# A change to a kernel

A Trainium2 kernel in raw Bass. Each change is traced through the code before it is run; then its result is given, and at the end why.

## The inputs

The reference program's inputs, by name, type and shape:

~~~text
x: float32 [32, 256, 256]
condB_t: float32 [32]
itok_B_34_63: int32 [32]
fside_Bx16xSxS_0: float32 [32, 16, 256, 256]
itok_B_0_7: int32 [32]
condB_dt: float32 [32]
mask_Bx1xSxS_bk0: bool [32, 1, 256, 256]
L0_cond_W1: float32 [128, 512]
L0_cond_b1: float32 [512]
L0_cond_W2: float32 [512, 512]
L0_cond_b2: float32 [512]
L0_cond_Wsc: float32 [512, 256]
L0_cond_bsc: float32 [256]
L0_cond_Wsh: float32 [512, 256]
L0_cond_bsh: float32 [256]
L0_cond_gamma: float32 [256, 256]
L0_cond_beta: float32 [256, 256]
L0_cond_W_in: float32 [256, 256]
L0_cond_b_in: float32 [256]
L0_cond_W_out: float32 [256, 256]
L0_cond_b_out: float32 [256]
L1_cond_W_ada: float32 [256, 512]
L1_cond_b_ada: float32 [512]
L1_cond_Wq: float32 [256, 256]
L1_cond_bq: float32 [256]
L1_cond_Wk: float32 [256, 256]
L1_cond_bk: float32 [256]
L1_cond_Wv: float32 [256, 256]
L1_cond_bv: float32 [256]
L1_cond_Wo: float32 [256, 256]
L1_cond_bo: float32 [256]
L1_cond_W1: float32 [256, 1024]
L1_cond_b1: float32 [1024]
L1_cond_W2: float32 [1024, 256]
L1_cond_b2: float32 [256]
L1_cond_g2: float32 [256]
L1_cond_beta2: float32 [256]
L2_cond_Wi: float32 [8, 256, 1024]
L2_cond_bi: float32 [8, 1024]
L2_cond_Wo: float32 [8, 1024, 256]
L2_cond_bo: float32 [8, 256]
L2_cond_gamma: float32 [8, 256]
L2_cond_beta: float32 [8, 256]
L3_cond_A_grid: float32 [2, 256, 256]
L3_cond_B_grid: float32 [3, 256, 256]
~~~

## The kernel

This version passes the check below. Parts that the changes do not touch are left out, as marked.

~~~python
import math
from contextlib import ExitStack
import concourse.bass as bass
import numpy as np
from concourse import mybir
BATCHES, SEQ, DIM, HEADS, FF, EXPERTS = 32, 256, 256, 16, 1024, 8
NOISE = 128
P = 128
HD = DIM // HEADS
CH = DIM // P
FC = FF // P
HEADS_PER_CHUNK = P // HD
HEADS_PER_GROUP = 4
GROUPS = HEADS // HEADS_PER_GROUP
RING = 3
BIAS_BUFFERS = 2
COEFS = K_MIXED, K_RIGHT, K_LEFT, K_ROW, K_MIDDLE, K_SECOND = range(6)
PARTS = 2
PV_LAG = 2
TWO_PI = 2.0 * math.pi
ROUND = 12582912.0
COND = 4 * CH
def stencil_matrices():
    first = np.zeros((SEQ, SEQ), np.float32)
    second = np.zeros((SEQ, SEQ), np.float32)
    for i in range(1, SEQ - 1):
        first[i, i - 1], first[i, i + 1] = -0.5, 0.5
        second[i, i - 1], second[i, i], second[i, i + 1] = 1.0, -2.0, 1.0
    first[0, :3] = (-1.5, 2.0, -0.5)
    first[-1, -3:] = (0.5, -2.0, 1.5)
    second[0, :4] = (2.0, -5.0, 4.0, -1.0)
    second[-1, -4:] = (-1.0, 4.0, -5.0, 2.0)
    return first, second
def build_program(nc, d, out):
    f32, f32r, i32, u8 = mybir.dt.float32, mybir.dt.float32r, mybir.dt.int32, mybir.dt.uint8
    ALU, ACT, AX = mybir.AluOpType, mybir.ActivationFunctionType, mybir.AxisListType
    PE_, DVE_ = nc.tensor, nc.vector
    ctx = ExitStack()
    with ctx:
        def sb(name, shape, dt=f32):
            return ctx.enter_context(nc.sbuf_tensor(name, [P] + shape, dt))
        def bank(name):
            return ctx.enter_context(nc.psum_tensor(name, [P, CH, DIM], f32))
        def sem(name):
            return ctx.enter_context(nc.semaphore(name))
# ... lines 46 to 63 left out
        expert = ctx.enter_context(nc.sbuf_tensor("expert", [1, BATCHES], i32))
# ... lines 65 to 68 left out
        NEG_HALF = 0
# ... lines 70 to 95 left out
        res = sb("res", [CH, DIM])
        S = [bank("S0"), bank("S1")]
        T = [bank("T0"), bank("T1")]
        C = bank("C")
        G = [bank("G0"), bank("G1")]
        F = bank("F")
        HIDDEN_BANKS = G[1], G[0], F
# ... lines 103 to 112 left out
        t_i = ctx.enter_context(nc.sbuf_tensor("t_i", [P, BATCHES], i32))
# ... lines 114 to 126 left out
        with nc.Block() as block:
            @block.sync
            def _(sp):
                sp.dma_start(cols[:, :], d["cols"]).then_inc(cond_loaded, 16)
                sp.dma_start(t_f[:, 0, :], d["condB_t"].rearrange("(a n) -> a n", a=1).to_broadcast([P, BATCHES])).then_inc(cond_loaded, 16)
                sp.dma_start(t_i[:, :], d["itok_B_34_63"].rearrange("(a n) -> a n", a=1).to_broadcast([P, BATCHES])).then_inc(cond_loaded, 16)
                sp.dma_start(dt_all[:, :], d["condB_dt"].rearrange("(a n) -> a n", a=1).to_broadcast([P, BATCHES])).then_inc(cond_loaded, 16)
                sp.dma_start(s_w1, d["L0_cond_W1"]).then_inc(cond_loaded, 16)
                sp.dma_start(s_select, d["select"]).then_inc(select_loaded, 16)
                for dst, name in stage_loads:
                    sp.dma_start(dst, d[name].rearrange("(c p) n -> p c n", p=P)).then_inc(cond_loaded, 16)
                for a in range(2):
                    sp.dma_start(grids[:, a, :, :], d["L3_cond_A_grid"][a, :, :].rearrange("(c p) n -> p c n", p=P)).then_inc(cond_loaded, 16)
                for a in range(3):
                    sp.dma_start(grids[:, 2 + a, :, :], d["L3_cond_B_grid"][a, :, :].rearrange("(c p) n -> p c n", p=P)).then_inc(cond_loaded, 16)
                sp.dma_start(w_q[:, :, :], d["L1_cond_Wq"].rearrange("(c p) n -> p c n", p=P)).then_inc(w_q_loaded, 16)
                for dst, name in weight_loads:
                    sp.dma_start(dst[:, :, :], d[name].rearrange("(c p) n -> p c n", p=P)).then_inc(weights_loaded, 16)
                for a, name in enumerate(("L0_cond_b_out", "L1_cond_bv", "L1_cond_bo", "L1_cond_b2")):
                    sp.dma_start(rows[:, a, :], d[name].rearrange("(a n) -> a n", a=1).to_broadcast([P, DIM])).then_inc(weights_loaded, 16)
                sp.dma_start(expert[:, :], d["itok_B_0_7"].rearrange("(a n) -> a n", a=1)).then_inc(expert_loaded, 16)
                sp.wait_ge(expert_loaded, 16)
                sp.wait_ge(weights_loaded, 16 * (len(weight_loads) + 4))
            @block.gpsimd
            def _(pool):
                pool.memset(ident[:, :], 0.0).then_inc(ident_zeroed, 1)
                pool.memset(mean_w[:, :], 1.0 / P).then_inc(tables_made, 1)
                pool.memset(consts[:, 0:4], -0.5).then_inc(ex1_free, 1)
                pool.memset(consts[:, 4:8], -0.5).then_inc(ex2_free, 1)
                pool.memset(consts[:, 8:16], -0.5).then_inc(ex_small_free, 1)
                pool.memset(edge_coef[:, :, :, :, :], 0.0).then_inc(edges_cleared, 1)
                pool.memset(v_band[:, :, :].bitcast(f32), 0.0).then_inc(band_cleared, 1)
                pool.wait_ge(ident_zeroed, 1)
                pool.affine_select(out=ident[:, :], in_=ident[:, :], compare_op=ALU.not_equal, fill=1.0,
                                   base=0, pattern=[[-1, P]], channel_multiplier=1).then_inc(tables_made, 1)
            @block.vector
            def _(dve):
# ... lines 164 to 204 left out
                for c in range(4):
                    dve.tensor_scalar(cond_all[:, :, c], F[:, 0, c * BATCHES:(c + 1) * BATCHES], cols[:, C_BSC + c:C_BSC + c + 1], 0.5, ALU.add, ALU.mult)
                for c in range(4):
                    dve.tensor_scalar(cond_all[:, :, 4 + c], F[:, 1, c * BATCHES:(c + 1) * BATCHES], cols[:, C_ADA + c:C_ADA + c + 1],
                                      1.0 if c < 2 else 0.0, ALU.add, ALU.add)
                dve.wait_ge(w_q_loaded, 16)
                dve.tensor_scalar(w_q[:, :, :], w_q[:, :, :], -1.0 / math.sqrt(HD), None, ALU.mult)
# ... lines 212 to 219 left out
                dve.drain()
                dve.tensor_tensor(out=coef[:, K_RIGHT, :, :], in0=prod[:, 1, :, :], in1=prod[:, 0, :, :], op=ALU.subtract)
                dve.tensor_tensor(out=coef[:, K_LEFT, :, :], in0=prod[:, 1, :, :], in1=prod[:, 0, :, :], op=ALU.add)
                N = DIM
# ... lines 224 to 236 left out
            def _(act):
                act.wait_ge(angles_ready, 1)
                act.activation(emb[:, 0:3, :], ang[:, 12:15, :], ACT.Sin).then_inc(sines_ready, 1)
                act.wait_ge(select_loaded, 16)
                act.activation(select[:, :, :, :].rearrange("p a i n -> p (a i n)"), s_select, ACT.Copy)
                act.wait_ge(silu_half, 1)
                act.activation(emb[:, 5:7, :], emb[:, 3:5, :], ACT.Tanh).then_inc(silu_tanh, 1)
                act.wait_ge(silu_half, 2)
                act.activation(hid[:, 4:8, :], hid[:, 0:4, :], ACT.Tanh).then_inc(silu_tanh, 1)
            @block.tensor
            def _(pe):
                pe.wait_ge(cond_loaded, 16 * 14)
                pe.wait_ge(emb_ready, 1)
                for c in range(4):
                    last = pe.matmul(G[0][:, 0, c * BATCHES:(c + 1) * BATCHES], s_w1[:, c * P:(c + 1) * P], emb[:, 0, :], start=True, stop=True)
                last.then_inc(mlp_mm, 1)
                for c in range(4):
                    for k in range(2):
                        pe.matmul(F[:, 1, c * BATCHES:(c + 1) * BATCHES], s_ada[:, k, c * P:(c + 1) * P], emb[:, 1 + k, :], start=k == 0, stop=k == 1)
                pe.wait_ge(mlp_act, 1)
                for c in range(4):
                    for k in range(4):
                        last = pe.matmul(G[1][:, 0, c * BATCHES:(c + 1) * BATCHES], s_w2[:, k, c * P:(c + 1) * P], hid[:, 8 + k, :], start=k == 0, stop=k == 3)
                last.then_inc(mlp_mm, 1)
                pe.wait_ge(mlp_act, 2)
                for w, base in ((s_wsc, 0), (s_wsh, 2)):
                    for c in range(2):
                        for k in range(4):
                            last = pe.matmul(F[:, 0, (base + c) * BATCHES:(base + c + 1) * BATCHES], w[:, k, c * P:(c + 1) * P], hid[:, 12 + k, :], start=k == 0, stop=k == 3)
                last.then_inc(mlp_mm, 1)
        xT_loaded, x_loaded, mask_loaded = sem("xT_loaded"), sem("x_loaded"), sem("mask_loaded")
        bias_loaded = [sem(f"bias_loaded{g}") for g in range(GROUPS)]
        ex1_loaded, ex2_loaded, ex_rows_loaded, ex_cols_loaded = (sem(n) for n in ("ex1_loaded", "ex2_loaded", "ex_rows_loaded", "ex_cols_loaded"))
        xT_free, x_free, mask_free = sem("xT_free"), sem("x_free"), sem("mask_free")
        bias_free = [sem(f"bias_free{g}") for g in range(GROUPS)]
        stored = sem("stored")
        momentsA1_ready, momentsA2_ready, act1_ready, act2_ready, xn_ready, xn2_ready, x3_ready = (sem(n) for n in (
            "momentsA1_ready", "momentsA2_ready", "act1_ready", "act2_ready", "xn_ready", "xn2_ready", "x3_ready"))
        q_parts_ready, k_parts_ready, v_read, v_band_ready, k_stacked, probsT_ready, attnT_ready, expert_read = (sem(n) for n in (
            "q_parts_ready", "k_parts_ready", "v_read", "v_band_ready", "k_stacked", "probsT_ready", "attnT_ready", "expert_read"))
        probs_ready, field_read, stats_read = sem("probs_ready"), sem("field_read"), sem("stats_read")
        hT_ready, ff1_ready, x1T_ready, x3T_ready, q_stacked, ex_hidden_ready = (sem(n) for n in (
            "hT_ready", "ff1_ready", "x1T_ready", "x3T_ready", "q_stacked", "ex_hidden_ready"))
        stats1_done, stats2_done, proj_done, mm2_done, ff2_done, v_done = (sem(n) for n in (
            "stats1_done", "stats2_done", "proj_done", "mm2_done", "ff2_done", "v_done"))
        scores_done, k_select_done, attnT_done, ex2_done, stencil_done = (sem(n) for n in (
            "scores_done", "k_select_done", "attnT_done", "ex2_done", "stencil_done"))
        probsT_done, mm1_done, hT_done, ff1_done, x1T_done, x3T_done, qk_done, q_select_done, ex1_done = (sem(n) for n in (
            "probsT_done", "mm1_done", "hT_done", "ff1_done", "x1T_done", "x3T_done", "qk_done", "q_select_done", "ex1_done"))
        half_ready, tanh_ready, h1_ready, logits_ready, res_ready = (sem(n) for n in (
            "half_ready", "tanh_ready", "h1_ready", "logits_ready", "res_ready"))
        qk_high_ready, probsT_high_ready, v_band_free, v_high_ready, exp_done = (sem(n) for n in (
            "qk_high_ready", "probsT_high_ready", "v_band_free", "v_high_ready", "exp_done"))
        varA_ready, rstdA_ready, varB_ready, rstdB_ready, varY_ready, rstdY_ready, x_bias_ready, x2_bias_ready = (sem(n) for n in (
            "varA_ready", "rstdA_ready", "varB_ready", "rstdB_ready", "varY_ready", "rstdY_ready", "x_bias_ready", "x2_bias_ready"))
        bias_masked, x3_for_bias, x3_bias_ready, y_ready, f_ready, edges_ready, terms_ready = (sem(n) for n in (
            "bias_masked", "x3_for_bias", "x3_bias_ready", "y_ready", "f_ready", "edges_ready", "terms_ready"))
        inner_ready, x1T_kept = sem("inner_ready"), sem("x1T_kept")
        AHEAD = 2
        LATER = HEADS - AHEAD
        def settle(eng, counts):
            for s, n in counts:
                eng.sem_inc(s, -n)
        def sync_body(sp, front, attention, tail):
            used = []
            def reuse(s):
                sp.wait_ge(s, 1)
                used.append(s)
            def chunked(src, b):
                return d[src][bass.ds(b, 1), :, :].rearrange("a (c p) n -> p (a c) n", p=P)
            def load_bias(b, g, free):
                if free is not None:
                    reuse(bias_free[free])
                src = d["fside"][bass.ds(b, 1), g, :, :].rearrange("a p (h c n) -> p (a h) c n", h=HEADS_PER_GROUP, c=CH)
                sp.dma_start(bias[:, g % BIAS_BUFFERS, :, :, :], src).then_inc(bias_loaded[g], 16)
            later = not (isinstance(front, int) and front == 0)
            if front is not None:
                if later:
                    reuse(xT_free)
                sp.dma_start(xT[:, :, :], chunked("xT", front)).then_inc(xT_loaded, 16)
                if later:
                    reuse(x_free)
                sp.dma_start(x[:, :, :], chunked("x", front)).then_inc(x_loaded, 16)
            if tail is not None:
                sp.wait_ge(expert_loaded, 16)
                e = sp.value_load(expert[0:1, bass.ds(tail, 1)], min_val=0, max_val=EXPERTS - 1)
                one = bass.ds(e, 1)
                reuse(ex1_free)
                sp.dma_start(w_ex1[:, :, :], d["L2_cond_Wi"][one, :, :].rearrange("a (c p) n -> p (a c) n", p=P)).then_inc(ex1_loaded, 16)
                reuse(ex_small_free)
                sp.dma_start(ex_cols[:, :], d["ex_bi"][one, :, :].rearrange("a p n -> p (a n)")).then_inc(ex_cols_loaded, 16)
                sp.dma_start(ex_rows[:, :, :].rearrange("p a n -> p (a n)"),
                             d["ex_rows"][one, :].to_broadcast([P, 3 * DIM])).then_inc(ex_rows_loaded, 16)
            if attention is not None:
                load_bias(attention, 2, 0)
            if tail is not None:
                reuse(ex2_free)
                sp.dma_start(w_ex2[:, :, :], d["L2_cond_Wo"][one, :, :].rearrange("a (c p) n -> p (a c) n", p=P)).then_inc(ex2_loaded, 16)
            if front is not None:
                if later:
                    reuse(mask_free)
                sp.dma_start(mask_u8[:, :, :], chunked("mask", front)).then_inc(mask_loaded, 16)
            if attention is not None:
                load_bias(attention, 3, 1)
            if front is not None:
                for g in range(BIAS_BUFFERS):
                    load_bias(front, g, g + 2 if attention is not None else None)
            if tail is not None:
                reuse(res_ready)
                sp.dma_start(out[bass.ds(tail, 1), :, :].rearrange("a (c p) n -> p (a c) n", p=P), res[:, :, :]).then_inc(stored, 16)
            if used:
                settle(sp, [(s, 1) for s in used])
        def transposes(pe, dst, src):
            for c in range(CH):
                for r in range(CH):
                    last = pe.transpose(dst[:, c, r * P:(r + 1) * P], src[:, r, c * P:(c + 1) * P], ident[:, :])
            return last
        def feature_major(pe, dst, w, srcT):
            for c in range(CH):
                for k in range(CH):
                    last = pe.matmul(dst[:, c, :], w[:, k, c * P:(c + 1) * P], srcT[:, k, :], start=k == 0, stop=k == CH - 1)
            return last
        def row_major(pe, dst, srcT, w, r, chunks):
            for k in range(chunks):
                last = pe.matmul(dst[:, r, :], srcT[:, k, r * P:(r + 1) * P], w[:, k, :], start=k == 0, stop=k == chunks - 1)
            return last
        def tensor_body(pe, front, attention, tail):
            def hidden_layer(w, srcT, done, read, groups):
                for j in groups:
                    if j == len(HIDDEN_BANKS):
                        pe.wait_ge(read, 1)
                    for u in range(CH):
                        c = CH * j + u
                        for k in range(CH):
                            last = pe.matmul(HIDDEN_BANKS[j % 3][:, u, :], w[:, k, c * P:(c + 1) * P], srcT[:, k, :], start=k == 0, stop=k == CH - 1)
                    last.then_inc(done, 1)
            def scores(h):
                part = P // 2 * (h % 2)
                for r in range(CH):
                    last = pe.matmul(S[h % 2][:, r, :], q_stack[part:part + P // 2, h // 2, r * P:(r + 1) * P],
                                     k_stack[part:part + P // 2, h // 2, :], start=True, stop=True)
                last.then_inc(scores_done, 1)
            def values(h):
                g, j = h // HEADS_PER_GROUP, h % HEADS_PER_GROUP
# ... lines 381 to 389 left out
                if j == HEADS_PER_GROUP - 1:
                    last.then_inc(attnT_done, 1)
            def stack(dst, parts, patterns, i):
                for c in range(CH):
                    for a in range(PARTS):
                        last = pe.matmul(dst[:, c, :], select[:, patterns[a], i, :], parts[:, a, c, :], start=a == 0, stop=a == 1)
                return last
            for h in range(HEADS):
                if h == HEADS - 2 and front:
                    settle(pe, [(s, 1) for s in (momentsA1_ready, act1_ready, momentsA2_ready, act2_ready, xn_ready, x1T_ready, q_parts_ready)] + [(stats_read, 2)])
                if h == HEADS - 2 and tail:
                    settle(pe, [(field_read, 1)] + [(s, 1) for s in (xn2_ready, hT_ready, x3_ready, x3T_ready)] + ([(expert_read, 1)] if front else [])
                           + [(ff1_ready, 4), (ex1_loaded, 16), (ex2_loaded, 16), (ex_hidden_ready, 4)])
                if attention:
                    pe.wait_ge(probs_ready, h + 1)
                    transposes(pe, T[h % 2], probs[:, h % RING, :, :]).then_inc(probsT_done, 1)
                    if h + AHEAD < HEADS:
                        scores(h + AHEAD)
                    if h >= PV_LAG:
                        values(h - PV_LAG)
# ... lines 410 to 412 left out
                if h == 1 and tail:
                    pe.wait_ge(field_read, 1)
                    pe.wait_ge(hT_ready, 1)
                    hidden_layer(w_ff1, hT, ff1_done, ff1_ready, (0, 1))
# ... lines 417 to 431 left out
                if h == 5 and tail:
                    row_major(pe, G[1], hidden, w_ff2, 1, FC).then_inc(ff2_done, 1)
                if h == 5 and front:
                    pe.wait_ge(momentsA2_ready, 1)
# ... lines 436 to 456 left out
                if h == 10 and tail:
                    row_major(pe, G[1], hidden, w_ex2, 1, FC).then_inc(ex2_done, 1)
                if h == 10 and front:
                    pe.wait_ge(xn_ready, 1)
# ... lines 461 to 477 left out
            if front:
                pe.wait_ge(k_parts_ready, 1)
                for i in range(4):
                    if i == 1:
                        pe.wait_ge(v_read, 1)
                    if i >= 2:
                        pe.wait_ge(k_stacked, i - 1)
                    stack((G[1], F)[i % 2], k_parts, (2, 3), i).then_inc(k_select_done, 1)
                    if i < 2:
                        pe.wait_ge(q_stacked, i + 1)
# ... lines 488 to 495 left out
            if attention:
                pe.wait_ge(attnT_ready, GROUPS)
                for r in range(CH):
                    for g in range(GROUPS):
                        last = pe.matmul(G[1][:, r, :], attnT[:, g, r * P:(r + 1) * P], w_o[:, g, :], start=g == 0, stop=g == GROUPS - 1)
                        if g == 0:
                            for c in range(CH):
                                pe.matmul(G[1][:, r, c * P:(c + 1) * P], x1T_kept_sb[:, c, r * P:(r + 1) * P], ident[:, :], start=False, stop=False)
                last.then_inc(proj_done, 1)
            if tail:
                pe.wait_ge(inner_ready, 1)
                for r in range(CH):
                    for k in range(CH):
                        pe.matmul(G[0][:, r, :], firstT[:, k, r * P:(r + 1) * P], diff[:, 0, k, :], start=k == 0, stop=False)
                        last = pe.matmul(G[0][:, r, :], secondT[:, k, r * P:(r + 1) * P], prod[:, 2, k, :], start=False, stop=k == CH - 1)
                last.then_inc(stencil_done, 1)
            if front:
                pe.wait_ge(v_band_ready, 1)
            counts = []
            if front:
# ... lines 516 to 520 left out
            settle(pe, counts)
        def v_places(r, part):
            lo = P - 32 + HD * part
            return v_band[:, r, :].rearrange("p (h x) -> p h x", x=P)[:, 0:HEADS, lo:lo + HD]
        def v_heads(src, r):
            return src[:, r, :].rearrange("p (h e) -> p h e", e=HD)
        def scalar_body(act, front, attention, tail):
            def affine(dst, src, scale, shift):
                for c in range(CH):
                    last = act.activation(dst[:, c, :], src[:, c, :], ACT.Identity,
                                          bias=shift[:, c:c + 1], scale=scale[:, c:c + 1] if scale is not None else 1.0)
                return last
            def softmax(h, k):
                for r in range(CH):
                    act.wait_ge(logits_ready, CH * k + r + 1)
                    p = probs[:, h % RING, r, :]
                    last = act.activation(p, p, ACT.Exp, scale=-1.0, bias=neg_max[:, h % 2, r, h:h + 1], accum_out=denom[:, r, h:h + 1])
                last.then_inc(exp_done, 1)
                if h % HEADS_PER_GROUP == HEADS_PER_GROUP - 1:
                    act.drain().then_inc(bias_free[h // HEADS_PER_GROUP], 1)
            def query_stack(i):
                act.wait_ge(q_select_done, i + 1)
                act.activation(q_stack[:, i::4, :], S[i % 2][:, :, :], ACT.Copy).then_inc(q_stacked, 1)
            def qk_high(parts, src, bias_cols, k):
                act.wait_ge(qk_done, k)
                affine(parts[:, 0, :, :], src, None, bias_cols).then_inc(qk_high_ready, 1)
            for h in range(HEADS):
# ... lines 548 to 551 left out
                if attention:
                    act.wait_ge(probsT_done, h + 1)
                    act.activation(probsT[:, 0, h % RING, :, :], T[h % 2][:, :, :], ACT.Copy).then_inc(probsT_high_ready, 1)
                if h == 0 and tail is not None:
                    act.wait_ge(hT_done, 1)
# ... lines 557 to 600 left out
            if front:
                query_stack(2)
                query_stack(3)
                for h in range(AHEAD):
                    softmax(h, (LATER if attention else 0) + h)
                act.wait_ge(v_band_free, 1)
                for r in range(CH):
                    last = act.activation(v_places(r, 0), v_heads(v, r), ACT.Copy)
                last.then_inc(v_high_ready, 1)
            heads = (LATER if attention else 0) + (AHEAD if front else 0)
            counts = [(logits_ready, CH * heads)] if front or attention else []
            if front:
                counts += [(q_select_done, 4), (v_band_free, 1)]
            elif attention:
                act.wait_ge(x1T_kept, 1)
                counts += [(x1T_kept, 1)]
            if attention:
                counts += [(probsT_done, HEADS)]
            settle(act, counts)
        def vector_body(dve, front, attention, tail, first_store):
            def layer_moments(src, s6, s2, var, eps):
                for r in range(CH):
                    dve.bn_stats(out=s6[:, r, :], in_=src[:, r, :])
                dve.drain()
                for r in range(CH):
                    dve.bn_aggr(out=s2[:, r, :], in_=s6[:, r, :])
                dve.drain()
                return dve.tensor_scalar(var[:, :], s2[:, :, 1], eps, None, ALU.add)
            def normalise(dst, src, s2, rstd):
                for r in range(CH):
                    last = dve.tensor_scalar(dst[:, r, :], src[:, r, :], s2[:, r, 0:1], rstd[:, r:r + 1], ALU.subtract, ALU.mult)
                return last
            def partition_moments(src, k):
                dve.bn_stats(out=stat6[:, 0, :], in_=src[:, :, :].rearrange("p c n -> p (c n)"))
                dve.drain()
                dve.bn_aggr(out=stat2[:, 0, :], in_=stat6[:, 0, :])
                dve.drain()
                dve.tensor_copy(stat4[:, 2 * k:2 * k + 1], stat2[:, 0, 0:1])
                dve.scalar_tensor_tensor(out=stat4[:, 2 * k + 1:2 * k + 2], in0=stat2[:, 0, 0:1], scalar=stat2[:, 0, 0:1], in1=stat2[:, 0, 1:2],
                                         op0=ALU.mult, op1=ALU.add)
                return dve.drain()
            def global_variance():
                dve.tensor_copy(stat2[:, 1, :], F[:, 0, 0:2]).then_inc(stats_read, 1)
                dve.drain()
                dve.scalar_tensor_tensor(out=varA[:, 1:2], in0=stat2[:, 1, 0:1], scalar=stat2[:, 1, 0:1], in1=stat2[:, 1, 1:2],
                                         op0=ALU.mult, op1=ALU.subtract)
                dve.drain()
                return dve.tensor_scalar(varA[:, 0:1], varA[:, 1:2], -1.0, 1e-5, ALU.mult, ALU.add)
            def silu_argument(src, free):
                ins = dve.scalar_tensor_tensor(out=h1[:, :, :], in0=src[:, :, :], scalar=stat2[:, 1, 0:1], in1=gammaT[:, :, :],
                                               op0=ALU.subtract, op1=ALU.mult)
                if free is not None:
                    ins.then_inc(free, 1)
                dve.drain()
                dve.scalar_tensor_tensor(out=h1[:, :, :], in0=h1[:, :, :], scalar=rstdA[:, 0:1], in1=betaT[:, :, :], op0=ALU.mult, op1=ALU.add)
                dve.drain()
                for c in range(CH):
                    last = dve.tensor_scalar(half_w[:, c, :], h1[:, c, :], cond[:, c:c + 1], cond[:, 2 + c:3 + c], ALU.mult, ALU.add)
                return last
            def silu_product():
                return dve.scalar_tensor_tensor(out=gate[:, :, :], in0=gate[:, :, :], scalar=1.0, in1=half_w[:, :, :], op0=ALU.add, op1=ALU.mult)
            def logits(h, k):
                dve.wait_ge(scores_done, k + 1)
                dve.wait_ge(bias_masked, k + 1)
                for r in range(CH):
                    dve.tensor_tensor_reduce(out=probs[:, h % RING, r, :], in0=S[h % 2][:, r, :],
                                             in1=bias[:, h // HEADS_PER_GROUP % BIAS_BUFFERS, h % HEADS_PER_GROUP, r, :], scale=1.0, scalar=3.0e38,
                                             op0=ALU.add, op1=ALU.min, accum_out=neg_max[:, h % 2, r, h:h + 1]).then_inc(logits_ready, 1)
            def softmax_division(h, k):
                dve.wait_ge(exp_done, k + 1)
                dve.reciprocal(inv[:, :, h:h + 1], denom[:, :, h:h + 1])
                dve.drain()
                for r in range(CH):
                    p = probs[:, h % RING, r, :]
                    last = dve.tensor_scalar(p, p, inv[:, r, h:h + 1], None, ALU.mult)
                last.then_inc(probs_ready, 1)
            def group_output(g):
                dve.wait_ge(attnT_done, g + 1)
                dve.tensor_copy(attnT[:, g, :], C[:, g % 2, :]).then_inc(attnT_ready, 1)
            def qk_low(parts, src, bias_cols, k):
                dve.wait_ge(qk_high_ready, k)
                for c in range(CH):
                    last = dve.scalar_tensor_tensor(out=parts[:, 1, c, :], in0=src[:, c, :], scalar=bias_cols[:, c:c + 1], in1=parts[:, 0, c, :],
                                                    op0=ALU.add, op1=ALU.subtract)
                return last
            for h in range(HEADS):
                if h == 0 and tail is not None:
                    dve.drain().then_inc(field_read, 1)
                if h == HEADS - 2 and front is not None:
                    settle(dve, [(xT_loaded, 16), (stats1_done, 1), (rstdA_ready, 3), (tanh_ready, 2), (h1_ready, 1), (stats2_done, 1), (mm2_done, 1),
                                 (x_bias_ready, 1), (qk_high_ready, 2), (v_done, 1)])
                if h == HEADS - 2 and tail is not None:
                    settle(dve, [(rstdY_ready, 1), (ff2_done, 1), (x2_bias_ready, 1), (ex2_done, 1), (x3_bias_ready, 1), (f_ready, 1)])
                if attention:
                    if h + AHEAD < HEADS:
                        logits(h + AHEAD, h)
                    dve.wait_ge(probsT_high_ready, h + 1)
                    dve.tensor_tensor(out=probsT[:, 1, h % RING, :, :], in0=T[h % 2][:, :, :], in1=probsT[:, 0, h % RING, :, :], op=ALU.subtract)\
                        .then_inc(probsT_ready, 1)
                    if h + AHEAD < HEADS:
                        softmax_division(h + AHEAD, h)
                    if h % HEADS_PER_GROUP == PV_LAG - 1 and h >= HEADS_PER_GROUP:
                        group_output(h // HEADS_PER_GROUP - 1)
                if h == 0 and front is not None:
                    dve.tensor_copy(cond[:, :], cond_all[:, bass.ds(front, 1), :].rearrange("p a n -> p (a n)"))
                    dve.wait_ge(xT_loaded, 16)
                    dve.bn_stats(out=stat6[:, 0, :], in_=xT[:, :, :].rearrange("p c n -> p (c n)"))
                    dve.drain()
# ... lines 709 to 726 left out
                if h == 5 and tail is not None:
                    dve.wait_ge(ff2_done, 1)
                    dve.wait_ge(x2_bias_ready, 1)
                    dve.tensor_tensor(out=x3[:, :, :], in0=G[1][:, :, :], in1=x2_bias[:, :, :], op=ALU.add).then_inc(x3_ready, 1)
                    dve.drain().then_inc(x3_for_bias, 1)
# ... lines 732 to 749 left out
                if h == 10 and tail is not None:
                    dve.wait_ge(ex2_done, 1)
                    dve.wait_ge(x3_bias_ready, 1)
                    dve.tensor_tensor(out=y[:, :, :], in0=G[1][:, :, :], in1=x3_bias[:, :, :], op=ALU.add).then_inc(ex2_free, 1)
                    d_ = dve.drain()
                    if front is not None:
                        d_.then_inc(expert_read, 1)
                    layer_moments(y, statB6, statB2, varB, 1e-12).then_inc(varY_ready, 1)
                if h == 11 and front is not None:
                    qk_low(q_parts, F, q_cols, 1).then_inc(q_parts_ready, 1)
                if h == 11 and tail is not None:
                    dve.wait_ge(rstdY_ready, 1)
                    normalise(y, y, statB2, rstdB).then_inc(y_ready, 1)
                if h == 12 and front is not None:
                    qk_low(k_parts, G[1], cols[:, C_BK:C_BK + CH], 2).then_inc(k_parts_ready, 1)
                if h == 13 and front is not None:
                    dve.wait_ge(v_done, 1)
                    dve.tensor_tensor(out=v[:, :, :], in0=F[:, :, :], in1=rows[:, B_V:B_V + 1, :].to_broadcast([P, CH, DIM]), op=ALU.add)\
                        .then_inc(v_read, 1)
                if h == 12 and tail is not None:
                    dve.wait_ge(f_ready, 1)
                    for a in range(2):
                        for side in range(2):
                            lo = (DIM - 4) * side
                            dve.tensor_tensor(out=edge[:, a, :, side, :], in0=f[:, :, lo:lo + 4], in1=edge_coef[:, a, :, side, :], op=ALU.mult)
                    dve.drain()
                    dst = diff[:, :, :, :].rearrange("p a c n -> p (a c) n")[:, :, 0:DIM:DIM - 1]
                    dve.tensor_reduce(out=dst, in_=edge[:, :, :, :, :].rearrange("p a c s j -> p (a c) s j"), axis=AX.X, op=ALU.add).then_inc(edges_ready, 1)
            if front is not None:
                for i in range(4):
                    dve.wait_ge(k_select_done, i + 1)
                    dve.tensor_copy(k_stack[:, i::4, :], (G[1], F)[i % 2][:, :, :]).then_inc(k_stacked, 1)
            if attention:
                group_output(GROUPS - 1)
            if front is not None:
                dve.drain().then_inc(v_band_free, 1)
                for h in range(AHEAD):
                    logits(h, (LATER if attention else 0) + h)
                for h in range(AHEAD):
                    softmax_division(h, (LATER if attention else 0) + h)
                if not attention:
                    dve.wait_ge(v_high_ready, 1)
                    for r in range(CH):
                        last = dve.tensor_tensor(out=v_places(r, 1), in0=v_heads(v, r), in1=v_places(r, 0), op=ALU.subtract)
                    last.then_inc(v_band_ready, 1)
            if attention:
                dve.wait_ge(proj_done, 1)
                dve.tensor_tensor(out=x2[:, :, :], in0=G[1][:, :, :], in1=rows[:, B_O:B_O + 1, :].to_broadcast([P, CH, DIM]), op=ALU.add)
                dve.drain()
                layer_moments(x2, statB6, statB2, varB, 1e-5).then_inc(varB_ready, 1)
                if front is not None:
                    dve.wait_ge(v_high_ready, 1)
                    for r in range(CH):
                        last = dve.tensor_tensor(out=v_places(r, 1), in0=v_heads(v, r), in1=v_places(r, 0), op=ALU.subtract)
                    last.then_inc(v_band_ready, 1)
            if attention:
                dve.wait_ge(rstdB_ready, 1)
                normalise(xn2, x2, statB2, rstdB).then_inc(xn2_ready, 1)
            if tail is not None:
                dve.tensor_copy(dt[:, :], dt_all[:, bass.ds(tail, 1)])
                dve.drain()
                dve.wait_ge(terms_ready, 1)
                dve.scalar_tensor_tensor(out=field[:, :, :], in0=diff[:, 1, :, :], scalar=dt[:, 0:1], in1=f[:, :, :], op0=ALU.mult, op1=ALU.add)
                dve.drain()
                dve.wait_ge(stencil_done, 1)
                if not first_store:
                    dve.wait_ge(stored, 16)
                dve.scalar_tensor_tensor(out=res[:, :, :], in0=G[0][:, :, :], scalar=dt[:, 0:1], in1=field[:, :, :], op0=ALU.mult, op1=ALU.add)
                dve.drain()
                dve.tensor_scalar(res[:, :, :], res[:, :, :], 0.0, None, ALU.max).then_inc(res_ready, 1)
            counts = [(s, (LATER if attention else 0) + (AHEAD if front is not None else 0)) for s in (scores_done, bias_masked, exp_done)] \
                if attention or front is not None else []
            if front is not None:
                counts += [(k_select_done, 4), (v_high_ready, 1)]
            if attention:
                counts += [(probsT_high_ready, HEADS), (attnT_done, GROUPS), (proj_done, 1), (rstdB_ready, 1)]
            if tail is not None:
                counts += [(terms_ready, 1), (stencil_done, 1)]
                if not first_store:
                    counts += [(stored, 16)]
            settle(dve, counts)
        def pool_body(pool, front, attention, tail):
            def rsqrt(var, rstd, n):
                return pool.tensor_tensor(out=rstd[:, 0:n], in0=var[:, 0:n], in1=consts[:, NEG_HALF:NEG_HALF + n], op=ALU.pow)
            def mask_bias(heads):
                for h in heads:
                    if h % HEADS_PER_GROUP == 0:
                        pool.wait_ge(bias_loaded[h // HEADS_PER_GROUP], 16)
                    t = bias[:, h // HEADS_PER_GROUP % BIAS_BUFFERS, h % HEADS_PER_GROUP, :, :]
                    pool.tensor_tensor(out=t, in0=mask_far[:, :, :], in1=t, op=ALU.subtract).then_inc(bias_masked, 1)
            def product(slot, k):
                return pool.tensor_tensor(out=prod[:, slot, :, :], in0=coef[:, k, :, :], in1=f[:, :, :], op=ALU.mult)
            def add_row(dst, src, row):
                return pool.tensor_tensor(out=dst[:, :, :], in0=src[:, :, :], in1=row.to_broadcast([P, CH, DIM]), op=ALU.add)
            for h in range(HEADS):
                if attention:
                    if h + HEADS_PER_GROUP < HEADS:
                        mask_bias(range(h + HEADS_PER_GROUP, h + HEADS_PER_GROUP + 1))
                if h == 1 and front:
                    pool.wait_ge(varA_ready, 1)
# ... lines 850 to 853 left out
                if h == 5 and tail:
                    pool.wait_ge(x3_for_bias, 1)
                    pool.wait_ge(ex_rows_loaded, 16)
                    add_row(x3_bias, x3, ex_rows[:, 0:1, :]).then_inc(x3_bias_ready, 1)
                if h == 5 and front:
                    pool.wait_ge(varA_ready, 2)
# ... lines 860 to 865 left out
                if h == 10 and tail:
                    pool.wait_ge(varY_ready, 1)
                    rsqrt(varB, rstdB, CH).then_inc(rstdY_ready, 1)
                if h == 11 and front:
                    pool.wait_ge(mask_loaded, 16)
                    pool.drain()
                    pool.tensor_scalar(mask_far[:, :, :], mask_u8[:, :, :], 1.0e38, 1.0, ALU.mult, ALU.mult).then_inc(mask_free, 1)
                    pool.drain()
                if h == 11 and tail:
                    pool.wait_ge(y_ready, 1)
                    pool.tensor_tensor(out=f[:, :, :], in0=y[:, :, :], in1=ex_rows[:, 1:2, :].to_broadcast([P, CH, DIM]), op=ALU.mult)
                    pool.drain()
                    add_row(f, f, ex_rows[:, 2:3, :]).then_inc(f_ready, 1)
                    pool.drain().then_inc(ex_small_free, 1)
                if h == 12 and tail:
                    product(0, K_MIXED)
                    product(1, K_ROW)
                    product(2, K_SECOND)
                    pool.drain()
                    pool.tensor_tensor(out=diff[:, 0, :, 1:DIM - 1], in0=prod[:, 0, :, 2:DIM], in1=prod[:, 0, :, 0:DIM - 2], op=ALU.subtract)
                    pool.drain()
                    pool.wait_ge(edges_ready, 1)
                    pool.tensor_tensor(out=diff[:, 0, :, :], in0=diff[:, 0, :, :], in1=prod[:, 1, :, :], op=ALU.subtract).then_inc(inner_ready, 1)
                    pool.drain()
                if h == 13 and front:
                    mask_bias(range(2))
                if h == 14 and tail:
                    product(0, K_RIGHT)
                    product(1, K_LEFT)
                    pool.drain()
                    pool.tensor_tensor(out=diff[:, 1, :, 1:DIM - 1], in0=prod[:, 0, :, 2:DIM], in1=prod[:, 1, :, 0:DIM - 2], op=ALU.add)
                    pool.drain()
                    product(0, K_MIDDLE)
                    pool.drain()
                    pool.tensor_tensor(out=diff[:, 1, :, :], in0=diff[:, 1, :, :], in1=prod[:, 0, :, :], op=ALU.subtract).then_inc(terms_ready, 1)
            if front:
                mask_bias(range(2, HEADS_PER_GROUP))
            if attention:
                pool.wait_ge(varB_ready, 1)
                rsqrt(varB, rstdB, CH).then_inc(rstdB_ready, 1)
                add_row(x2_bias, x2, rows[:, B_FF2:B_FF2 + 1, :]).then_inc(x2_bias_ready, 1)
            counts = []
            if front:
                counts += [(mask_loaded, 16), (x_loaded, 16), (varA_ready, 3), (bias_loaded[0], 16)]
            if attention:
                counts += [(s, 16) for s in bias_loaded[1:]] + [(varB_ready, 1)]
            if tail:
                counts += [(varY_ready, 1), (x3_for_bias, 1), (ex_rows_loaded, 16), (y_ready, 1), (edges_ready, 1)]
            settle(pool, counts)
        def program(eng, body, **first):
            body(eng, 0, None, None)
            body(eng, 1, 0, None)
            body(eng, 2, 1, 0, **first)
            with eng.Fori(2, BATCHES - 1) as i:
                body(eng, i + 1, i, i - 1)
            body(eng, None, BATCHES - 1, BATCHES - 2)
            body(eng, None, None, BATCHES - 1)
        def flags(body):
            return lambda eng, front, attention, tail: body(eng, front is not None, attention is not None, tail is not None)
        with nc.Block() as block:
            @block.sync
            def _(sp):
                program(sp, sync_body)
            @block.tensor
            def _(pe):
                program(pe, flags(tensor_body))
            @block.scalar
            def _(act):
                program(act, lambda eng, f_, a_, t_: scalar_body(eng, f_ is not None, a_ is not None, t_))
            @block.vector
            def _(dve):
                program(dve, lambda eng, f_, a_, t_, first_store=False: vector_body(eng, f_, a_ is not None, t_, first_store),
                        first_store=True)
                dve.wait_ge(stored, 16)
            @block.gpsimd
            def _(pool):
                program(pool, flags(pool_body))
def columns(v):
    return np.asarray(v).reshape(-1, P).T
def kernel(**inputs):
# ... lines 946 to 970 left out
    arrays = {
        "x": g["x"], "xT": g["x"].transpose(0, 2, 1),
        "mask": g["mask_Bx1xSxS_bk0"].reshape(BATCHES, SEQ, SEQ),
        "fside": g["fside_Bx16xSxS_0"].reshape(BATCHES, GROUPS, HEADS_PER_GROUP, CH, P, SEQ).transpose(0, 1, 4, 2, 3, 5)
        .reshape(BATCHES, GROUPS, P, HEADS_PER_GROUP * CH * SEQ),
        "cols": cols, "gammaT": g["L0_cond_gamma"].T, "betaT": g["L0_cond_beta"].T, "firstT": first.T, "secondT": second.T,
        "select": select.reshape(P, 16 * P), "Wo_twice": np.concatenate([w_o, w_o], axis=1).reshape(PARTS * DIM, DIM),
# ... lines 978 to 986 left out
    for n, a in arrays.items():
        a = np.ascontiguousarray(a)
        sent[f"in_{n}"] = a
        d[n] = nc.dram_tensor(f"in_{n}", a.shape, _mybir.dt.from_np(a.dtype), kind="ExternalInput").ap()
    out = nc.dram_tensor("out", (BATCHES, SEQ, DIM), _mybir.dt.float32, kind="ExternalOutput").ap()
# ... lines 992 to 995 left out
~~~

## The check

Each version is built for the chip and then run in the instruction-level simulator with its race detector on. The run must end, and the outputs must be finite and agree with the reference within bounds. A version can fail by a data race, a semaphore race, a deadlock, NaN or inf, wrong values, a read of memory that it has not written, or a refusal by the build. The simulator fills memory that was never written with NaN and refuses most reads of bytes that still belong to an earlier tile.

## Change 1, to the kernel above

~~~diff
--- before.py
+++ after.py
@@ -297,6 +297,8 @@
         def settle(eng, counts):
             for s, n in counts:
                 eng.sem_inc(s, -n)
+        def store(sp, b):
+            sp.dma_start(out[bass.ds(b, 1), :, :].rearrange("a (c p) n -> p (a c) n", p=P), res[:, :, :]).then_inc(stored, 16)
         def sync_body(sp, front, attention, tail):
             used = []
             def reuse(s):
@@ -327,6 +329,9 @@
                 sp.dma_start(ex_cols[:, :], d["ex_bi"][one, :, :].rearrange("a p n -> p (a n)")).then_inc(ex_cols_loaded, 16)
                 sp.dma_start(ex_rows[:, :, :].rearrange("p a n -> p (a n)"),
                              d["ex_rows"][one, :].to_broadcast([P, 3 * DIM])).then_inc(ex_rows_loaded, 16)
+            if tail is not None and not (isinstance(tail, int) and tail == 0):
+                reuse(res_ready)
+                store(sp, tail - 1)
             if attention is not None:
                 load_bias(attention, 2, 0)
             if tail is not None:
@@ -341,9 +346,6 @@
             if front is not None:
                 for g in range(BIAS_BUFFERS):
                     load_bias(front, g, g + 2 if attention is not None else None)
-            if tail is not None:
-                reuse(res_ready)
-                sp.dma_start(out[bass.ds(tail, 1), :, :].rearrange("a (c p) n -> p (a c) n", p=P), res[:, :, :]).then_inc(stored, 16)
             if used:
                 settle(sp, [(s, 1) for s in used])
         def transposes(pe, dst, src):
@@ -684,8 +686,6 @@
                                                     op0=ALU.add, op1=ALU.subtract)
                 return last
             for h in range(HEADS):
-                if h == 0 and tail is not None:
-                    dve.drain().then_inc(field_read, 1)
                 if h == HEADS - 2 and front is not None:
                     settle(dve, [(xT_loaded, 16), (stats1_done, 1), (rstdA_ready, 3), (tanh_ready, 2), (h1_ready, 1), (stats2_done, 1), (mm2_done, 1),
                                  (x_bias_ready, 1), (qk_high_ready, 2), (v_done, 1)])
@@ -766,7 +766,7 @@
                     dve.wait_ge(v_done, 1)
                     dve.tensor_tensor(out=v[:, :, :], in0=F[:, :, :], in1=rows[:, B_V:B_V + 1, :].to_broadcast([P, CH, DIM]), op=ALU.add)\
                         .then_inc(v_read, 1)
-                if h == 12 and tail is not None:
+                if h == 14 and tail is not None:
                     dve.wait_ge(f_ready, 1)
                     for a in range(2):
                         for side in range(2):
@@ -781,30 +781,30 @@
                     dve.tensor_copy(k_stack[:, i::4, :], (G[1], F)[i % 2][:, :, :]).then_inc(k_stacked, 1)
             if attention:
                 group_output(GROUPS - 1)
+                settle(dve, [(probsT_high_ready, HEADS), (attnT_done, GROUPS)])
             if front is not None:
                 dve.drain().then_inc(v_band_free, 1)
                 for h in range(AHEAD):
                     logits(h, (LATER if attention else 0) + h)
                 for h in range(AHEAD):
                     softmax_division(h, (LATER if attention else 0) + h)
-                if not attention:
-                    dve.wait_ge(v_high_ready, 1)
-                    for r in range(CH):
-                        last = dve.tensor_tensor(out=v_places(r, 1), in0=v_heads(v, r), in1=v_places(r, 0), op=ALU.subtract)
-                    last.then_inc(v_band_ready, 1)
+                dve.wait_ge(v_high_ready, 1)
+                for r in range(CH):
+                    last = dve.tensor_tensor(out=v_places(r, 1), in0=v_heads(v, r), in1=v_places(r, 0), op=ALU.subtract)
+                last.then_inc(v_band_ready, 1)
+            if attention or front is not None:
+                heads = (LATER if attention else 0) + (AHEAD if front is not None else 0)
+                settle(dve, [(s, heads) for s in (scores_done, bias_masked, exp_done)] + ([(k_select_done, 4), (v_high_ready, 1)] if front is not None else []))
             if attention:
                 dve.wait_ge(proj_done, 1)
                 dve.tensor_tensor(out=x2[:, :, :], in0=G[1][:, :, :], in1=rows[:, B_O:B_O + 1, :].to_broadcast([P, CH, DIM]), op=ALU.add)
                 dve.drain()
                 layer_moments(x2, statB6, statB2, varB, 1e-5).then_inc(varB_ready, 1)
-                if front is not None:
-                    dve.wait_ge(v_high_ready, 1)
-                    for r in range(CH):
-                        last = dve.tensor_tensor(out=v_places(r, 1), in0=v_heads(v, r), in1=v_places(r, 0), op=ALU.subtract)
-                    last.then_inc(v_band_ready, 1)
-            if attention:
                 dve.wait_ge(rstdB_ready, 1)
                 normalise(xn2, x2, statB2, rstdB).then_inc(xn2_ready, 1)
+                settle(dve, [(proj_done, 1), (rstdB_ready, 1)])
+                if tail is None:
+                    dve.drain().then_inc(field_read, 1)
             if tail is not None:
                 dve.tensor_copy(dt[:, :], dt_all[:, bass.ds(tail, 1)])
                 dve.drain()
@@ -815,19 +815,10 @@
                 if not first_store:
                     dve.wait_ge(stored, 16)
                 dve.scalar_tensor_tensor(out=res[:, :, :], in0=G[0][:, :, :], scalar=dt[:, 0:1], in1=field[:, :, :], op0=ALU.mult, op1=ALU.add)
-                dve.drain()
+                dve.drain().then_inc(field_read, 1)
                 dve.tensor_scalar(res[:, :, :], res[:, :, :], 0.0, None, ALU.max).then_inc(res_ready, 1)
-            counts = [(s, (LATER if attention else 0) + (AHEAD if front is not None else 0)) for s in (scores_done, bias_masked, exp_done)] \
-                if attention or front is not None else []
-            if front is not None:
-                counts += [(k_select_done, 4), (v_high_ready, 1)]
-            if attention:
-                counts += [(probsT_high_ready, HEADS), (attnT_done, GROUPS), (proj_done, 1), (rstdB_ready, 1)]
             if tail is not None:
-                counts += [(terms_ready, 1), (stencil_done, 1)]
-                if not first_store:
-                    counts += [(stored, 16)]
-            settle(dve, counts)
+                settle(dve, [(terms_ready, 1), (stencil_done, 1)] + ([] if first_store else [(stored, 16)]))
         def pool_body(pool, front, attention, tail):
             def rsqrt(var, rstd, n):
                 return pool.tensor_tensor(out=rstd[:, 0:n], in0=var[:, 0:n], in1=consts[:, NEG_HALF:NEG_HALF + n], op=ALU.pow)
@@ -884,12 +875,12 @@
                     pool.drain()
                     pool.tensor_tensor(out=diff[:, 0, :, 1:DIM - 1], in0=prod[:, 0, :, 2:DIM], in1=prod[:, 0, :, 0:DIM - 2], op=ALU.subtract)
                     pool.drain()
+                if h == 13 and front:
+                    mask_bias(range(2))
+                if h == 14 and tail:
                     pool.wait_ge(edges_ready, 1)
                     pool.tensor_tensor(out=diff[:, 0, :, :], in0=diff[:, 0, :, :], in1=prod[:, 1, :, :], op=ALU.subtract).then_inc(inner_ready, 1)
                     pool.drain()
-                if h == 13 and front:
-                    mask_bias(range(2))
-                if h == 14 and tail:
                     product(0, K_RIGHT)
                     product(1, K_LEFT)
                     pool.drain()
@@ -926,6 +917,8 @@
             @block.sync
             def _(sp):
                 program(sp, sync_body)
+                sp.wait_ge(res_ready, 1)
+                store(sp, BATCHES - 1)
             @block.tensor
             def _(pe):
                 program(pe, flags(tensor_body))
~~~

### Trace

1. The hunks, in order.
   - A new helper `store(sp, b)` holds the DMA `res` → `out[b]`, with `stored` +16.
   - `sync_body` gains `reuse(res_ready)` and `store(sp, tail - 1)` after the `w_ex1`, `ex_cols` and `ex_rows` loads, skipped for int tail 0. The store of `tail` at the body's end goes away.
   - DVE loses the h == 0 drain that raised `field_read`.
   - The DVE edge block (`f_ready`, `edge`, `diff`, `edges_ready`) moves from h == 12 to h == 14.
   - After the head loop, the final `counts` split into several `settle` calls. `v_places(r, 1)` is written before `proj_done` is awaited in every front body. `field_read` is raised after `normalise` when there is no tail, or after the `G[0]` read when there is one.
   - On Pool, the `edges_ready` wait and `inner_ready` move from h == 12 to h == 14, behind `mask_bias(range(2))`.
   - Sync ends with `wait_ge(res_ready, 1)` and `store(sp, BATCHES - 1)`.

2. Store indices. Body (2,1,0) has tail 0 and stores nothing. Loop trip i = 2 has tail 1 and stores 0; i = 16 has tail 15 and stores 14; i = 30 has tail 29 and stores 28. The two closing bodies store 29 and 30, and the added lines store 31. That is 32 stores, each batch once.

3. Is `res` overwritten while a DMA reads it? DVE writes batch 0 without a wait (`first_store`). Each of the 31 later writes follows `dve.wait_ge(stored, 16)`, and `settle` removes 16 each time. The trailing DVE wait takes the 32nd. The Trainium skill states that a full 16 means all data has landed, and only one store is in flight at a time. This access is ordered.

4. Can `res_ready` go wrong, since Sync subtracts only at its body's end while DVE may add before that? The next DVE increment needs `stored` ≥ 16, hence Sync's wait has already passed. The value goes 1, 2, 1, or 1, 0, 1, and the next Sync wait sits behind its own subtraction. The final value is 1, after the last store's wait. It balances.

5. Does Sync running further ahead reach a buffer too early? Next-body loads of `xT`, `x`, `w_ex1` and `ex_cols`/`ex_rows` each sit behind `xT_free`, `x_free`, `ex1_free` and `ex_small_free`. The last is raised by Pool's drain after the rows 1 and 2 reads. A load may add 16 to `ex_rows_loaded` before Pool's end-of-body −16, but Pool's h == 5 wait is already past and its next wait follows the subtraction. Some increments of the free semaphores are in lines left out, and the diff does not touch them.

6. `field_read` by hand. Body (1,0,None) raises it to 1. PE in body (2,1,0) waits for it at h == 1 and subtracts 1 at h == 14. DVE raises it again after `stencil_done`, which PE issues after that subtraction. The increment rides on a drain after the read of `G[0]`, and the `x2` read of `G[1]` is earlier on DVE. The final `max` on `res` is no longer covered, but it touches no PSUM. The last body leaves 1, which nobody waits for.

7. The split settles. `probsT_high_ready` −16 and `attnT_done` −4 come after the sixteenth and fourth waits. `scores_done`, `bias_masked` and `exp_done` are subtracted after the last `softmax_division`. `v_high_ready` and `k_select_done` are subtracted after their waits, and `proj_done` and `rstdB_ready` after theirs. None precedes its own wait. Moving `v_places(r, 1)` before `proj_done` needs `v_high_ready`, which ACT raises after `exp_done` for the front heads and `v_band_free`; DVE has already provided both.

8. The moved edge block has a subtraction near it. At the top of h == 14 DVE still runs, unchanged by the diff:
   `if h == HEADS - 2 and tail is not None: settle(dve, [... (x3_bias_ready, 1), (f_ready, 1)])`.
   HEADS − 2 = 14. The block now reads `if h == 14 and tail is not None: dve.wait_ge(f_ready, 1)`, further down the same trip. Which runs first? In program order the subtraction does.

9. Values of `f_ready` in body (2,1,0), the first with a tail. It starts at 0. Pool at h == 11 does `add_row(f, f, ...).then_inc(f_ready, 1)`, giving 1. DVE passes h == 12 and 13 without touching it. At h == 14 `sem_inc(f_ready, -1)` gives 0. Then `wait_ge(f_ready, 1)` sees 0. In the old order the wait was at h == 12 and the subtraction at 14, so 1 was seen first.

10. Can another increment rescue the wait? The printed increment occurs once per body. Pool then proceeds to h == 14 and stops at `pool.wait_ge(edges_ready, 1)`. `edges_ready` comes only from the DVE `tensor_reduce` behind the stuck wait. Pool therefore cannot reach the next body's h == 11 and its next `f_ready` increment. DVE waits for Pool and Pool waits for DVE.

11. Does timing matter? If DVE subtracts before Pool adds, the subtraction takes the value below 0, and the two still sum to 0, so no order gives the wait its 1. Printed lines do not force Pool's addition before the subtraction: head 15's mask, which DVE's h == 13 logits need, is issued before the `f_ready` work in Pool's h == 11. That leaves a possible complaint about the unordered subtraction, but every order sums to 0.

12. The Pool side otherwise. `prod[:, 0]` is overwritten by `product(0, K_RIGHT)` only after the h == 12 difference and its drain. `prod[:, 2]`, which PE reads, is not rewritten in that body. The moved `diff[:, 0]` subtraction follows the drained h == 12 write. Nothing new arises there.

13. Weighing. The store rotation, `field_read` and the split settles hold. The edge block moved into the head index whose opening lines already subtract `f_ready`, so its wait never finds 1 in the first body with a tail. That is met before any loop trip. A semaphore-order report on the −1 against Pool's +1 is only possible, and ranks below the certain stop. The forecast is a hang: DVE on `f_ready`, Pool on `edges_ready`, and PE and Sync behind them.

Verdict before the run: it deadlocks (chance of passing: 3 in 100).

### Result

The version failed with a semaphore race.

~~~text
SemaphoreRace: DVE (I-3525) decrements semaphore 204:f_ready from 1 to 0 but is not ordered with Pool (I-4342): it can find less than the 1 it removes, which takes it below 0.
~~~

## Trying a fix

Steps 8, 9 and 11 found it. DVE's I-3525 is the h == 14 subtraction from 204:f_ready, ahead of its wait; I-4342 is on Pool, which raises it. The subtraction must follow the wait, so it joins DVE's final tail settle.

~~~diff
--- before.py
+++ after.py
@@ -691,5 +691,5 @@
                                  (x_bias_ready, 1), (qk_high_ready, 2), (v_done, 1)])
                 if h == HEADS - 2 and tail is not None:
-                    settle(dve, [(rstdY_ready, 1), (ff2_done, 1), (x2_bias_ready, 1), (ex2_done, 1), (x3_bias_ready, 1), (f_ready, 1)])
+                    settle(dve, [(rstdY_ready, 1), (ff2_done, 1), (x2_bias_ready, 1), (ex2_done, 1), (x3_bias_ready, 1)])
                 if attention:
                     if h + AHEAD < HEADS:
@@ -819,5 +819,5 @@
                 dve.tensor_scalar(res[:, :, :], res[:, :, :], 0.0, None, ALU.max).then_inc(res_ready, 1)
             if tail is not None:
-                settle(dve, [(terms_ready, 1), (stencil_done, 1)] + ([] if first_store else [(stored, 16)]))
+                settle(dve, [(f_ready, 1), (terms_ready, 1), (stencil_done, 1)] + ([] if first_store else [(stored, 16)]))
         def pool_body(pool, front, attention, tail):
             def rsqrt(var, rstd, n):
~~~

Every tail body now waits for f_ready to reach 1 and removes it afterwards. Pool's next increment needs y_ready from DVE's next body, so it follows the subtraction. The other names in the h == 14 list have their printed waits earlier. The remaining risk is a second fault from Sync running further ahead or from left-out users of field_read; the printed free semaphores make that unlikely. Chance of passing: 87 in 100.

The patched version passed the check.

The run confirms that `f_ready` no longer races and that no second fault was hidden behind it; the patched version was not run on a chip. The patch cures the fault: DVE again subtracts only after its own wait. It gives up nothing of the change, and no printed line shows another wait left behind its subtraction. Neither hunk was tested alone, so the run does not prove each one separately.

## Why change 1 failed

A decrement must be ordered after the increments it consumes, whatever value it happens to find. The rule comes from the message, which reports a step from 1 to 0 and objects that the decrement "can find less". In the passing kernel the wait at `h == 12` gave DVE that order before the head-14 subtraction.

A chip would be harmed too (not run). By the code's arithmetic the wait finds 0, while Pool stops at `pool.wait_ge(edges_ready, 1)`, which only the blocked DVE code can raise.

The trace in hindsight. Steps 8 to 10 found the right lines, and the hang they derive still follows from the code. Step 13 went wrong: it called the report on the -1 against Pool's +1 "only possible" and ranked it below "the certain stop". It was assumed that an ordering fault counts only on a schedule where the value really drops below 0. The message was raised on a schedule where it did not.

Step 11 had the deciding fact: printed lines do not force Pool's addition before the subtraction. The missing order is therefore as certain as the hang. The decrement also comes before the wait in the trip, so the checker meets it first. Step 11 needed to be joined to that program order.

One phrase in step 7 is wrong: DVE does not provide `exp_done`, which ACT raises in `softmax`. DVE has waited for it in `softmax_division`, so the step's conclusion holds. The patched version keeps the moved store, `field_read` and the split settles, and passes, as steps 3, 4, 6 and 7 concluded for them.

To carry over. When a wait moves later in a body that resets its semaphores by decrement, check that every decrement still follows the wait. If it does not, and nothing else orders it after the increment, the unordered decrement can be reported before the hang that lies behind it, as here.
